# A change to a kernel

A Trainium2 kernel in raw Bass. Each change is traced through the code before it is run; then its result is given, and at the end why.

## The inputs

From the reference program:

~~~python
kernel_name = 'mk_metaformer_d1_conv_nhwc256_r2_c9ecb4'
~~~

The reference program's inputs, by name, type and shape:

~~~text
x: float32 [16, 32, 32, 128]
L0_conv_w1: float32 [1, 1, 128, 32]
L0_conv_b1: float32 [1, 1, 1, 32]
L0_conv_w2: float32 [3, 3, 128, 32]
L0_conv_b2: float32 [1, 1, 1, 32]
L0_conv_w3: float32 [1, 1, 128, 1]
L0_conv_b3: float32 [1, 1, 1, 1]
L0_ffn_W_gat: float32 [128, 16]
L0_ffn_att_src: float32 [4, 4]
L0_ffn_att_dst: float32 [4, 4]
L0_ffn_b_gat: float32 [16]
L0_ffn_ln_gamma: float32 [16]
L0_ffn_ln_beta: float32 [16]
L0_ffn_W1: float32 [4, 128, 256]
L0_ffn_b1: float32 [4, 256]
L0_ffn_W2: float32 [4, 256, 128]
L0_ffn_b2: float32 [4, 128]
L0_ffn_edge_index: int32 [2, 524288]
~~~

## The kernel

This version passes the check below. Parts that the changes do not touch are left out, as marked.

~~~python
from contextlib import ExitStack
import concourse.bass as bass
from concourse import mybir
F32, I32, BF16 = mybir.dt.float32, mybir.dt.int32, mybir.dt.bfloat16
ALU, ACT, AX = mybir.AluOpType, mybir.ActivationFunctionType, mybir.AxisListType
P = 128
N_IMG, IMG_H, IMG_W, C = 16, 32, 32, 128
M = N_IMG * IMG_H * IMG_W
E = 524288
HEADS, EXPERTS = 4, 4
HE = HEADS * EXPERTS
HID = 2 * C
GROUPS, IMGS = 4, 4
TILES = IMGS * IMG_H * IMG_W // P
CHUNK = 512
CHUNKS = TILES * P // CHUNK
TPC = CHUNK // P
PADH, PADW = IMG_H + 2, IMG_W + 2
QUAD = 32
TAPS = [(dy, dx) for dy in range(3) for dx in range(3)]
FFN_CHUNKS = M // CHUNK
ROW = E // P
SRC_BITS = 14
KEY_BIAS = 512
REAL_END, VALID_END = M, 2 * M
BLOCKS = ROW // P
LEVELS = 7
BANK_T = 4
# ... lines 29 to 38 stand in the diff
STEPS = P // (LANES * NODES)
TERMS = SLOTS + 1
TAIL_BUFS = 4
NEG = -1e30
ROUND_MAGIC = 12582912.0
def key_bits_as_float(j):
    import numpy as np
    return float(np.array((j + KEY_BIAS) << SRC_BITS, np.int32).view(np.float32))
def program(nc, x, w1, b1, w2, b2, w3, b3, w_gat, att_src, att_dst, b_gat, ln_gamma, ln_beta,
            ffn_w1, ffn_b1, ffn_w2, ffn_b2, edge_index, out):
    ctx = ExitStack()
    with ctx:
        def sb(name, shape, dt=F32):
            return ctx.enter_context(nc.sbuf_tensor(name, shape, dt))
        def ps(name, shape, dt=F32):
            return ctx.enter_context(nc.psum_tensor(name, shape, dt))
        def sem(name):
            return ctx.enter_context(nc.semaphore(name))
        def bc(ap, axis, shape):
            return ap.unsqueeze(axis).to_broadcast(shape)
        x1_dram = nc.dram_tensor("x1_dram", [M, C], F32).ap()
# ... lines 60 to 66 stand in the diff
        XG = sb("XG", [P, TILES * C])
        ARENA_A = sb("ARENA_A", [P, IMGS * PADH * PADW])
        ARENA_D = sb("ARENA_D", [P, IMGS * PADH * PADW])
        ARENA_Y = sb("ARENA_Y", [P, 4 * CHUNK])
# ... lines 71 to 73 left out
        Y = [ARENA_Y[:, i * CHUNK:(i + 1) * CHUNK].rearrange("p (t c) -> p t c", c=C) for i in range(2)]
        YT = [ARENA_Y[:, (2 + i) * CHUNK:(3 + i) * CHUNK] for i in range(2)]
        HH = ARENA_A[:, 0:8 * CHUNK].rearrange("p (m n) -> p m n", n=CHUNK)
        YE = ARENA_D[:, 0:TPC * CHUNK].rearrange("p (t n) -> p t n", n=CHUNK)
        zeros = XT[:, (GROUPS - 1) * TILES * P:(GROUPS - 1) * TILES * P + P * WIDTH]
        node_rows = XG[:, 0:P * WIDTH].rearrange("p (l f) -> p l f", f=WIDTH)
        def node4(arena, at):
            return arena[:, at:at + P * HEADS].rearrange("p (l g) -> p l g", g=HEADS)
        a_dst, run_max, denom = (node4(XG, P * WIDTH + i * P * HEADS) for i in range(3))
# ... lines 83 to 89 stand in the diff
            assert at[0] <= M
            return XT[:, at[0] - n:at[0]]
        slot_rows = [in_xt(NODES * TERMS * WIDTH).rearrange("p (c k w) -> p c k w", c=NODES, w=WIDTH)
# ... lines 93 to 105 stand in the diff
        sign_bits = sb("sign_bits", [P, 8], I32)
        cw1, cw1_blocks = sb("cw1", [P, QUAD]), sb("cw1_blocks", [QUAD, 4, QUAD])
        comp, comp_d = (KC[0:QUAD, i * 1024:i * 1024 + 4 * (P + 4)].rearrange("p (i n) -> p i n", i=4) for i in range(2))
        w3_row, rec_a, rec_b = (KC[:, 2048 + i * P:2048 + (i + 1) * P] for i in range(3))
# ... lines 110 to 120 left out
        key_counts, key_totals = sb("key_counts", [P, 2]), sb("key_totals", [P, 2])
        counts_f, counts_i = sb("counts_f", [1, 4]), sb("counts_i", [1, 4], I32)
        iota_i, iota_f = sb("iota_i", [P, 2 * P], I32), sb("iota_f", [P, 2 * P])
        piv_i, piv_f = sb("piv_i", [P, 3, PIVOTS], I32), sb("piv_f", [P, 2, PIVOTS])
        hot_hi, hot_lo = sb("hot_hi", [P, 2, 2 * P], BF16), sb("hot_lo", [P, 2, P], BF16)
        hist = sb("hist", [P, 2, P])
        cum = KC[:, 3584:3584 + 2 * P].rearrange("p (g l) -> p g l", l=P)
        hist_tot, hist_off = sb("hist_tot", [P, 2]), sb("hist_off", [P, 2])
        win_i, win_f, thresholds = sb("win_i", [P, 2 * P], I32), sb("win_f", [P, 2 * P]), sb("thresholds", [P, 2 * P])
        starts, degree, max_deg = sb("starts", [P, 2, P + 1]), sb("degree", [P, 2, P]), sb("max_deg", [P, 1])
        src_buf = [sb(f"src_buf{h}", [P, COLS], I32) for h in range(2)]
        row_buf = [KC[:, h * COLS * WIDTH:(h + 1) * COLS * WIDTH].rearrange("p (t f) -> p t f", f=WIDTH) for h in range(2)]
# ... lines 133 to 140 stand in the diff
        gate = node4(KC, 2560)
        gate_t = KC[:, 3072:3584].rearrange("p (x l) -> p x l", x=EXPERTS)
        TA = [ps(f"TA{i}", [P, CHUNK]) for i in range(2)]
        MB = [ps(f"MB{i}", [P, CHUNK]) for i in range(2)]
        Z = ps("Z", [P, 2, CHUNK])
        PF = [ps(f"PF{i}", [P, CHUNK]) for i in range(2)]
        H = MB[0][:, 0:2 * P].rearrange("p (g l) -> p g l", l=P)
        PO = MB[1]
        names = """weights_in consts edges_in x_in comp_pe comp_dve
            var_ready std_ready norm_ready y_ready xres_ready yt_ready yt_out step1_ready a1_out
            conv_stage dz_out relu_out step3_ready x1_ready node_ready node_out_done node_stored x1_stored
# ... lines 152 to 160 stand in the diff
            [sem(f"{n}{h}") for h in range(2)] for n in ("src_copied", "rows_gathered", "rows_stored"))
        slot_idx_ready, slots_gathered, slots_used, e_ready, e_exp = (
# ... lines 163 to 169 stand in the diff
        x1_chunks = x1_dram.rearrange("(s t p) c -> s p t c", t=TPC, p=P)
        out_chunks = out.rearrange("b h w c -> (b h w) c").rearrange("(s t p) c -> s p t c", t=TPC, p=P)
        exp_chunks = expert_dram.rearrange("(s t p) c -> s p t c", t=TPC, p=P)
        node_groups = node_dram.rearrange("(g t p) c -> g p t c", t=TILES, p=P)
        adst_groups = adst_dram.rearrange("(g t p) c -> g p t c", t=TILES, p=P)
        payload_cols = payload[0:E].rearrange("(c t q) f -> c q t f", t=COLS, q=P)
        key_windows = keys_dram.rearrange("(r w) -> r w", w=STRIDE)
        keys_t = KB[:, :].rearrange("q (p j) -> q j p", j=BLOCKS)
        by_head = lambda ap: ap.rearrange("p l (g x) -> p l g x", g=HEADS)
        N_WEIGHTS = 24
# ... lines 180 to 186 stand in the diff
        @block.sync
        def _(sp):
            sp.dma_start(x_tiles, x_groups[0]).then_inc(S["x_in"], 16)
            edge_rows = edge_index.rearrange("a (p f) -> a p f", p=P)
            sp.dma_start(KA[:, :].bitcast(I32), edge_rows[0]).then_inc(S["edges_in"], 16)
            sp.dma_start(KB[:, :].bitcast(I32), edge_rows[1]).then_inc(S["edges_in"], 16)
# ... lines 193 to 212 left out
            for dst, src in loads:
                sp.dma_start(dst, src, allow_slow_non_contiguous=True).then_inc(S["weights_in"], 16)
            assert len(loads) == N_WEIGHTS - 1
            sp.wait_ge(S["consts"], 1)
            sp.dma_start(payload[0:E].rearrange("(a p b) f -> p a (b f)", p=P, b=P),
                         bc(zeros, 1, [P, E // (P * P), P * WIDTH])).then_inc(S["zeros_stored"], 16)
            sp.dma_start(payload[E:E + SLOTS], zeros[0:SLOTS, 0:WIDTH]).then_inc(S["zeros_stored"], 16)
            for g in range(GROUPS):
                sp.wait_ge(S["x1_ready"], CHUNKS * (g + 1))
                sp.dma_start(x1_groups[g], x_tiles).then_inc(S["x1_stored"], 16)
                sp.wait_ge(S["node_out_done"], CHUNKS * (g + 1))
                sp.dma_start(node_groups[g], node_out[:, :, 0:WIDTH]).then_inc(S["node_stored"], 16)
                sp.dma_start(adst_groups[g], node_out[:, :, WIDTH:]).then_inc(S["node_stored"], 16)
                sp.wait_ge(S["x1_stored"], 16 * (g + 1))
                sp.wait_ge(S["y_ready"], 2 * CHUNKS * (g + 1))
                if g + 1 < GROUPS:
                    sp.dma_start(x_tiles, x_groups[g + 1]).then_inc(S["x_in"], 16)
            sp.wait_ge(S["node_stored"], 32 * GROUPS)
            sp.dma_start(node_rows, node_dram.rearrange("(p l) f -> p l f", l=P)).then_inc(S["nodes_in"], 16)
# ... lines 232 to 262 stand in the diff
        @block.gpsimd
        def _(pool):
            pool.memset(zeros, 0.0).then_inc(S["consts"], 1)
            pool.memset(ident[:, :], 0.0).then_inc(S["consts"], 1)
# ... lines 267 to 275 left out
            pool.iota(win_i[:, :], [[M, 2], [1, P]], KEY_BIAS, P).then_inc(S["consts"], 1)
            pool.memset(ARENA_A[:, :], 0.0).then_inc(S["consts"], 1)
            pool.memset(ARENA_D[:, :], 0.0).then_inc(S["consts"], 1)
            for n, dist in enumerate((1, 2, 1)):
                pool.wait_ge(S["swap_ready"], n + 1)
                for q in range(4):
                    a, b = QUAD * q, QUAD * (q ^ dist)
# ... lines 283 to 314 stand in the diff
                with pool.Fori(0, STEPS) as i:
                    for h in range(LANES):
                        pool.wait_ge(slot_idx_ready[h], r * (STEPS + 1) + i + 1)
                        pool.wait_ge(slots_used[h], r * STEPS + i + 1)
                        settled(pool)
# ... lines 320 to 330 stand in the diff
            pe.wait_ge(S["consts"], 11)
            pe.wait_ge(S["weights_in"], 16 * (N_WEIGHTS - 1))
            pe.transpose(TA[0][0:QUAD, 0:P], cw1[:, :], ident[:, :]).then_inc(S["comp_pe"], 1)
            for i in range(3):
# ... lines 335 to 338 left out
            for i in range(4):
                last = pe.transpose(MB[0][:, QUAD * i:QUAD * (i + 1)], comp[:, i, 0:P], ident[0:QUAD, 0:QUAD])
            last.then_inc(S["comp_pe"], 1)
            pe.wait_ge(S["comp_dve"], 8)
            def norm_step1(g):
                for k in range(CHUNKS + 1):
# ... lines 345 to 347 left out
                    if k >= 1:
# ... lines 349 to 351 left out
                        elif g:
                            pe.wait_ge(S["node_out_done"], g * CHUNKS)
                        pe.matmul(MB[j % 2][:, :], E1[:, :], YT[(n - 1) % 2], start=True, stop=True
                                  ).then_inc(S["step1_ready"], 1)
            def norm_nodes(g):
                for k in range(CHUNKS + 1):
# ... lines 358 to 360 left out
                    if k >= 1:
# ... lines 362 to 366 left out
                        for t in range(TPC):
                            tok = (j * TPC + t) * P
                            last = pe.matmul(MB[j % 2][:, t * P:t * P + 2 * HEADS + HE], XT[:, tok:tok + P],
                                             node_w[:, :], start=True, stop=True)
                        last.then_inc(S["node_ready"], 1)
            def transpose_chunk(n):
# ... lines 373 to 375 left out
                for t in range(TPC):
                    last = pe.transpose(TA[n % 2][:, t * P:(t + 1) * P], Y[n % 2][:, t, :], ident[:, :])
                last.then_inc(S["yt_ready"], 1)
            def convolution(g):
                pe.wait_ge(S["a1_out"], CHUNKS * (g + 1))
                for i in range(4):
# ... lines 382 to 386 left out
                    for half in range(2):
                        for t, (dy, dx) in enumerate(TAPS):
                            y0 = half * (IMG_H // 2) + dy
                            for q in range(IMGS):
# ... lines 391 to 394 left out
                                else:
                                    k0 = QUAD * (i - 1)
                                    last = pe.matmul(Z[QUAD * q:QUAD * (q + 1), half, :], cw2[k0:k0 + QUAD, t, :],
# ... lines 398 to 400 left out
            def step3(g):
                pe.wait_ge(S["relu_out"], g * 16 + 16)
                for c in range(CHUNKS):
# ... lines 404 to 406 left out
                    for t in range(TPC):
# ... lines 408 to 410 left out
                        last = pe.matmul(MB[j % 2][:, t * P:(t + 1) * P], ones[0:1, :], b3_row[:, :],
# ... lines 412 to 423 left out
            def experts(n):
                for m in range(8):
                    pe.wait_ge(S["hid_out"], n * 8 + m + 1)
                    pe.matmul(PF[m % 2][:, :], W1[:, m // 2, (m % 2) * P:(m % 2) * P + P],
                              XT[:, bass.ds(n * CHUNK, CHUNK)], start=True, stop=True).then_inc(S["hid_ready"], 1)
                pe.wait_ge(S["hid_out"], n * 8 + 10)
                for t in range(TPC):
                    pe.wait_ge(S["exp_out"], n * TPC + t + 1)
                    pe.matmul(Z[:, t % 2, :], ones[0:1, :], b2r[:, :], start=True, stop=False, skip_group_check=True)
                    for x_ in range(EXPERTS):
                        for kk in range(2):
                            last = pe.matmul(Z[:, t % 2, x_ * C:(x_ + 1) * C], HH[:, 2 * x_ + kk, t * P:(t + 1) * P],
                                             W2[:, 2 * x_ + kk, :], start=False, stop=True, skip_group_check=True)
                    last.then_inc(S["exp_ready"], 1)
            pe.wait_ge(S["yt_out"], NORMS)
            pe.wait_ge(S["rows_sorted"], 1)
            for n in range(EVACS):
                if n >= 2:
                    pe.wait_ge(S["keys_evacuated"], n - 1)
                for q in range(BANK_T):
                    j = BANK_T * n + q
                    last = pe.transpose(TA[n % 2][:, q * P:(q + 1) * P], KA[:, j * P:(j + 1) * P], ident[:, :])
                last.then_inc(S["keys_transposed"], 1)
            for t in range(PIVOTS):
                pe.wait_ge(S["hot_ready"], t + 1)
                for g in range(2):
                    last = pe.matmul(H[:, g, :], hot_hi[:, t % 2, g * P:(g + 1) * P], hot_lo[:, t % 2, :],
                                     start=t == 0 and g == 0, stop=t == PIVOTS - 1, skip_group_check=True)
                last.then_inc(S["hist_done"], 1)
            pe.wait_ge(S["hist_tot_ready"], 1)
# ... lines 454 to 461 stand in the diff
            for x_ in range(EXPERTS):
                last = pe.transpose(TA[0][:, x_ * P:(x_ + 1) * P], gate[:, :, x_], ident[:, :])
            last.then_inc(S["gate_tr"], 1)
        @block.scalar
        def _(act):
            act.wait_ge(S["consts"], 11)
            def norm_chunk(n, k):
                if n >= 2:
                    act.wait_ge(S["yt_ready"], n - 1)
                for t in range(TPC):
                    tt = TPC * k + t
                    last = act.activation(Y[n % 2][:, t, :], x_tiles[:, tt, :], ACT.Identity,
                                          scale=rstd[:, tt:tt + 1], bias=shift[:, tt:tt + 1])
                last.then_inc(S["y_ready"], 1)
            def norm_step1(g):
                act.wait_ge(S["norm_ready"], 2 * g + 1)
                for k in range(CHUNKS + 2):
                    n = g * 2 * CHUNKS + k
                    if k < CHUNKS:
                        norm_chunk(n, k)
                        for t in range(TPC):
                            tt = TPC * k + t
                            last = act.activation(x_tiles[:, tt, :], x_tiles[:, tt, :], ACT.Identity,
                                                  scale=rstd1[:, tt:tt + 1], bias=shift[:, tt:tt + 1])
                        last.then_inc(S["xres_ready"], 1)
# ... lines 487 to 540 left out
            def experts(n):
# ... lines 542 to 546 left out
                for t in range(TPC):
                    act.wait_ge(S["exp_ready"], n * TPC + t + 1)
                    act.activation(YE[:, t, :], Z[:, t % 2, :], ACT.Copy).then_inc(S["exp_out"], 1)
                act.wait_ge(S["exp_out"], 2 + (n + 1) * TPC)
# ... lines 551 to 554 left out
                               TA[n % 2][:, :].rearrange("p (q c) -> p q c", c=P), ACT.Copy
                               ).then_inc(S["keys_evacuated"], 1)
            act.sem_inc(S["hid_out"], 2)
            act.sem_inc(S["exp_out"], 2)
# ... lines 559 to 573 stand in the diff
            act.activation(tmp_a, tmp_a, ACT.Exp).then_inc(S["logits_exp"], 1)
            for s in range(FFN_CHUNKS):
                act.wait_ge(S["tail_done"], s + 1)
                act.dma_start(out_chunks[s], tail_x[s % TAIL_BUFS]).then_inc(tail_out[s % TAIL_BUFS], 16)
            for h in range(TAIL_BUFS):
                act.wait_ge(tail_out[h], 16 * (FFN_CHUNKS // TAIL_BUFS))
        @block.vector
        def _(dve):
            chain = [0]
            def link(ins):
                chain[0] += 1
                ins.then_inc(S["dve_chain"], 1)
                dve.wait_ge(S["dve_chain"], chain[0])
            tt, ts, stt, cp, red = (dve.tensor_tensor, dve.tensor_scalar, dve.scalar_tensor_tensor,
                                    dve.tensor_copy, dve.tensor_reduce)
            dve.wait_ge(S["consts"], 11)
            def normalise(n, eps):
                for t in range(TILES):
                    last = dve.bn_aggr(mean_var[:, t, :], bn[:, t, :])
# ... lines 593 to 599 left out
            def token_stats(g):
                dve.wait_ge(S["x_in"], 16 * (g + 1))
                for t in range(TILES):
                    last = dve.bn_stats(bn[:, t, :], x_tiles[:, t, :])
# ... lines 604 to 637 left out
            def make_keys():
# ... lines 639 to 658 left out
                for i, end in enumerate((REAL_END, VALID_END)):
                    link(ts(B, A, key_bits_as_float(end), 0.0, ALU.is_lt, ALU.add, accum_out=key_counts[:, i:i + 1]))
                dve.memset(counts_f[:, :], 0.0).then_inc(S["counted"], 1)
            def gather_count():
                dve.wait_ge(S["totals_ready"], 1)
# ... lines 664 to 670 stand in the diff
            def exchange(src, dst, run, stride, n=ROW):
                if 2 * run <= n:
                    def part(b, d, h):
                        return b.rearrange("p (b d g h j) -> p b d g h j", d=2, g=run // (2 * stride), h=2,
# ... lines 675 to 680 left out
                for d in turns:
                    tt(part(dst, d, 0), part(src, d, 0), part(src, d, 1), ALU.max if d else ALU.min)
                    last = tt(part(dst, d, 1), part(src, d, 0), part(src, d, 1), ALU.min if d else ALU.max)
# ... lines 684 to 746 left out
            for g in range(GROUPS):
# ... lines 748 to 750 left out
                for i in range(3):
                    dve.wait_ge(S["conv_stage"], g * 4 + i + 1)
                    if i == 0:
                        dve.wait_ge(S["a1_out"], CHUNKS * (g + 1))
                    for q in range(IMGS):
                        r = slice(QUAD * i, QUAD * (i + 1))
                        stt(DZ[r, q, 1:1 + IMG_H, 1:1 + IMG_W],
                            Z[QUAD * q:QUAD * (q + 1), :, :].rearrange("p h (a b) -> p (h a) b", b=IMG_W),
                            cb2[QUAD * q:QUAD * (q + 1), :], A1[r, q, 1:1 + IMG_H, 1:1 + IMG_W],
                            ALU.add, ALU.subtract).then_inc(S["dz_out"], 1)
                    sort_steps(7)
                for c in range(CHUNKS):
# ... lines 763 to 768 left out
                    for t in range(TPC):
                        last = dve.bn_stats(bn[:, TPC * c + t, :], x_tiles[:, TPC * c + t, :])
                link(last)
                dve.wait_ge(S["y_ready"], 2 * CHUNKS * g + CHUNKS)
                normalise(2 * g + 1, 1e-5)
                if g == 0:
                    gather_count()
                sort_steps(8)
            sort_steps(ROW)
# ... lines 778 to 783 stand in the diff
            link(ts(piv_i[:, 1, :], piv_i[:, 0, :], float(-KEY_BIAS), None, ALU.add))
            link(ts(piv_i[:, 0, :], piv_i[:, 1, :], 7, None, ALU.logical_shift_right))
            link(ts(piv_i[:, 2, :], piv_i[:, 1, :], P - 1, None, ALU.bitwise_and))
            link(cp(piv_f[:, 0, :], piv_i[:, 0, :]))
            link(cp(piv_f[:, 1, :], piv_i[:, 2, :]))
            for t in range(PIVOTS):
                if t >= 2:
                    dve.wait_ge(S["hist_done"], t - 1)
                ts(hot_hi[:, t % 2, :], iota_f[:, :], piv_f[:, 0, t:t + 1], None, ALU.is_equal)
                ts(hot_lo[:, t % 2, :], iota_f[:, 0:P], piv_f[:, 1, t:t + 1], None, ALU.is_equal
                   ).then_inc(S["hot_ready"], 1)
            dve.wait_ge(S["hist_done"], PIVOTS)
            link(cp(hist[:, :, :], H))
            for g in range(2):
                link(dve.tensor_tensor_scan(cum[:, g, :], ones[:, :], hist[:, g, :], 0.0, ALU.mult, ALU.add))
            cp(hist_tot[:, :], cum[:, :, P - 1]).then_inc(S["hist_tot_ready"], 1)
            dve.wait_ge(S["offsets_ready"], 1)
            link(cp(hist_off[:, :], PO[:, 0:2]))
# ... lines 802 to 832 stand in the diff
            link(red(n, PO[0:1, 0:P], AX.X, ALU.max))
            link(ts(n, n, 1.0 / SLOTS, 0.5 - 0.5 / SLOTS, ALU.mult, ALU.add))
# ... lines 835 to 849 stand in the diff
                    done[0] += 1
# ... lines 851 to 859 stand in the diff
                              ALU.is_ge))
                assert done[0] == ROUND_OPS
                waits_done()
                with dve.Fori(0, STEPS) as i:
                    step = r * STEPS + i
                    ops = [0]
                    def slot_link(ins):
                        ops[0] += 1
                        ins.then_inc(S["slot_chain"], 1)
                        dve.wait_ge(S["slot_chain"], step * SLOT_OPS + ops[0])
# ... lines 870 to 881 stand in the diff
                        slot_link(red(run_max[:, cols(h), :], exps[h].rearrange("p c k g -> p c g k"), AX.X, ALU.max))
# ... lines 883 to 894 stand in the diff
                                     bc(exps[h].rearrange("p c k g -> p (c k) g"), 3,
                                        [P, NODES * TERMS, HEADS, EXPERTS]), ALU.mult))
                        so_far = exps[h][:, :, SLOTS, :]
                        slot_link(tt(so_far, so_far, denom[:, cols(h), :], ALU.mult))
                        waits_done()
# ... lines 900 to 902 left out
                    for pair in range(0, LANES, 2):
                        weights(pair)
                        weights(pair + 1)
                        sums(pair)
                        dve.wait_ge(slots_used[pair], step + 2)
# ... lines 908 to 935 stand in the diff
            link(ts(node1[:, :], node1[:, :], 1.0 / HE, None, ALU.mult))
            link(tt(agg, agg, bc(node1[:, :], 2, [P, P, HE]), ALU.subtract))
            link(tt(tmp16, agg, agg, ALU.mult))
            link(red(node1[:, :], tmp16, AX.X, ALU.add))
            ts(node1[:, :], node1[:, :], 1.0 / HE, 1e-5, ALU.mult, ALU.add).then_inc(S["score_var"], 1)
# ... lines 941 to 956 left out
            tt(tmp_a, tmp_b, bc(node2[:, :], 2, [P, P, EXPERTS]), ALU.subtract).then_inc(S["logits_ready"], 1)
# ... lines 958 to 964 left out
            for s in range(FFN_CHUNKS):
                b = s % TAIL_BUFS
                dve.wait_ge(tail_in[b], 32 * (s // TAIL_BUFS + 1))
                for x_ in range(EXPERTS):
                    for t in range(TPC):
                        tile = TPC * s + t
                        last = stt(tail_x[b][:, t, :], tail_y[b][:, t, x_ * C:(x_ + 1) * C],
# ... lines 972 to 993 left out
~~~

## The check

Each version is built for the chip and then run in the instruction-level simulator with its race detector on. The run must end, and the outputs must be finite and agree with the reference within bounds. A version can fail by a data race, a semaphore race, a deadlock, NaN or inf, wrong values, a read of memory that it has not written, or a refusal by the build. The simulator fills memory that was never written with NaN and refuses most reads of bytes that still belong to an earlier tile. The race detector takes semaphore waits and drains, with what follows from them, as order. Queue order serves between TensorE's matmuls and transposes, except in the row-tile case below; on another engine it does not order a compute instruction's write after an earlier compute instruction's read, whatever the distance. It also counts as data races, when nothing orders them, two engines on one PSUM bank and 32-partition quadrant, reads included; two matmuls from different row tiles of one tiling mode into one bank and quadrant; and two Pool instructions in which different Q7 cores both read or both write the same 16 partitions, the cores being counted from each operand's start partition. A wait on an engine's compute instruction covers its earlier compute instructions. Most reads of SBUF or PSUM bytes last written under another tensor's name are refused, padding included.

## Change 1, to the kernel above

~~~diff
--- before.py
+++ after.py
@@ -29,10 +29,15 @@
 EVACS = BLOCKS // BANK_T
 STRIDE = 64
 PIVOTS = ROW // STRIDE
-WIN_COLS = 64
-WIN_BATCHES = P // WIN_COLS
+SHARE = 4
+SPAN = 2
+WINDOW = SPAN * STRIDE
+GROUPS_OF_NODES = 2 * P // SHARE
+WIN_COLS = 16
+WIN_BATCHES = GROUPS_OF_NODES // WIN_COLS
 WIDTH = HEADS + HE
 COLS = 16
+EARLY = 3
 SLOTS = 24
 NODES = 4
 LANES = 4
@@ -60,7 +65,7 @@
         expert_dram = nc.dram_tensor("expert_dram", [M, EXPERTS * C], F32).ap()
         node_dram = nc.dram_tensor("node_dram", [M, WIDTH], F32).ap()
         adst_dram = nc.dram_tensor("adst_dram", [M, HEADS], F32).ap()
-        keys_dram = nc.dram_tensor("keys_dram", [E], F32).ap()
+        keys_dram = nc.dram_tensor("keys_dram", [E + WINDOW], F32).ap()
         payload = nc.dram_tensor("payload", [E + SLOTS, WIDTH], F32).ap()
         KA, KB, KC = sb("KA", [P, ROW]), sb("KB", [P, ROW]), sb("KC", [P, ROW])
         XT = sb("XT", [P, M])
@@ -83,7 +88,6 @@
         agg = ARENA_D[:, TPC * CHUNK:TPC * CHUNK + P * HE].rearrange("p (l f) -> p l f", f=HE)
         tmp_a = node4(ARENA_D, TPC * CHUNK + P * HE)
         tmp_b = node4(ARENA_A, 8 * CHUNK)
-        e_last = node4(ARENA_Y, 0)
         at = [0]
         def in_xt(n):
             at[0] += n
@@ -93,13 +97,16 @@
                      for h in range(LANES)]
         e_buf = [in_xt(NODES * TERMS * HEADS) for h in range(LANES)]
         exps = [e.rearrange("p (c k g) -> p c k g", c=NODES, g=HEADS) for e in e_buf]
-        last_windows = [in_xt(NODES * STRIDE).rearrange("p (c w) -> p c w", w=STRIDE) for h in range(LANES)]
         msg = in_xt(NODES * TERMS * HE).rearrange("p (c k f) -> p c k f", c=NODES, f=HE)
         unused = in_xt(P * SLOTS).rearrange("p (l k) -> p l k", k=SLOTS)
         tmp16 = ARENA_A[:, 0:P * HE].rearrange("p (l f) -> p l f", f=HE)
         tail_y = [k[:, i * 2048:(i + 1) * 2048].rearrange("p (t n) -> p t n", n=CHUNK) for k in (KA, KB) for i in range(2)]
         tail_x = [KC[:, i * CHUNK:(i + 1) * CHUNK].rearrange("p (t c) -> p t c", c=C) for i in range(TAIL_BUFS)]
-        windows = [k[:, :].rearrange("p (c w) -> p c w", w=STRIDE) for k in (KA, KC)]
+        windows = [KA[:, i * 2048:(i + 1) * 2048].rearrange("p (c w) -> p c w", w=WINDOW) for i in range(2)]
+        below = KC[:, 1024:1024 + WIN_COLS * WINDOW].rearrange("p (c w) -> p c w", w=WINDOW)
+        win_at = KC[:, 3072:3072 + GROUPS_OF_NODES]
+        found = KC[:, 3200:3200 + WIN_COLS * SHARE].rearrange("p (c j) -> p c j", j=SHARE)
+        end_keys = KC[0:1, 3328:3328 + WINDOW]
         ident, ones = sb("ident", [P, P]), sb("ones", [P, P])
         before = sb("before", [P, P])
         signs, part_i = sb("signs", [P, 9]), sb("part_i", [P, 1], I32)
@@ -133,8 +140,8 @@
         last_row = sb("last_row", [P, WIDTH])
         slot_iota = sb("slot_iota", [P, SLOTS])
         slot_at, slot_end, slot_left = (ARENA_Y[:, 512 + i * P:512 + (i + 1) * P] for i in range(3))
-        slot_i = sb("slot_i", [P, 2, P + LANES * NODES], I32)
-        slot_idx = [sb(f"slot_idx{h}", [P, 2, NODES], I32) for h in range(LANES)]
+        slot_i = sb("slot_i", [P, P + LANES * NODES], I32)
+        slot_idx = [sb(f"slot_idx{h}", [P, NODES], I32) for h in range(LANES)]
         gat_par = sb("gat_par", [P, 3, HE])
         rank = KC[:, 2048:2560].rearrange("p (x l) -> p x l", x=EXPERTS)
         beat, node1, node2 = sb("beat", [P, P]), sb("node1", [P, P]), sb("node2", [P, P])
@@ -152,9 +159,10 @@
             zeros_stored hid_ready hid_out exp_ready exp_out exp_stored
             dve_chain counted counts_ready totals_ready
             swap_ready swapped rows_sorted keys_transposed keys_evacuated keys_stored sources_ready
-            hot_ready hist_done hist_tot_ready offsets_ready win_idx_ready starts_ready
-            boundary_in last_boundary_in last_starts_ready max_deg_ready max_deg_t rounds_ready
-            gpsimd_turns nodes_in merge_args merge_exps round_chain slot_chain vector_turns
+            hot_ready hist_done hist_tot_ready offsets_ready spread_ready spread_t window_rounds_ready win_idx_ready
+            windows_counted window_chain starts_ready end_keys_ready
+            boundary_ready max_deg_ready max_deg_t rounds_ready
+            gpsimd_turns nodes_in init_args init_exps round_chain slot_chain vector_turns
             score_var score_std logits_ready logits_exp gate_ready gate_tr tail_done""".split()
         S = {n: sem(n) for n in names}
         src_copied, rows_gathered, rows_stored = (
@@ -163,7 +171,7 @@
             [sem(f"{n}{h}") for h in range(LANES)]
             for n in ("slot_idx_ready", "slots_gathered", "slots_used", "e_ready", "e_exp"))
         tail_in, tail_out = ([sem(f"{n}{h}") for h in range(TAIL_BUFS)] for n in ("tail_in", "tail_out"))
-        win_in = [sem(f"win_in{i}") for i in range(WIN_BATCHES)]
+        win_in = [sem(f"win_in{i}") for i in range(2)]
         block = ctx.enter_context(nc.Block())
         x_groups = x.rearrange("b h w c -> (b h w) c").rearrange("(g t p) c -> g p t c", t=TILES, p=P)
         x1_groups = x1_dram.rearrange("(g t p) c -> g p t c", t=TILES, p=P)
@@ -180,7 +188,10 @@
         NORMS = GROUPS * 2 * CHUNKS
         def gather_trips(eng):
             eng.wait_ge(S["counts_ready"], 1)
-            return eng.value_load(counts_i[0:1, 0:1], min_val=1, max_val=ROW // (2 * COLS))
+            return eng.value_load(counts_i[0:1, 0:1], min_val=1, max_val=ROW // (2 * COLS) - EARLY)
+        def window_rounds(eng):
+            eng.wait_ge(S["window_rounds_ready"], 1)
+            return eng.value_load(counts_i[0:1, 2:3], min_val=1, max_val=E // WINDOW + 1)
         def slot_rounds(eng):
             eng.wait_ge(S["rounds_ready"], 1)
             return eng.value_load(counts_i[0:1, 1:2], min_val=1, max_val=-(-E // SLOTS))
@@ -232,31 +243,30 @@
             sp.dma_start(a_dst, adst_dram.rearrange("(p l) f -> p l f", l=P)).then_inc(S["nodes_in"], 16)
             sp.dma_start(last_row[:, :], node_dram[M - 1:M, :].to_broadcast([P, WIDTH])).then_inc(S["nodes_in"], 16)
             sp.wait_ge(S["rows_sorted"], 1)
-            sp.dma_start(keys_dram.rearrange("(p f) -> p f", p=P), KA[:, :]).then_inc(S["keys_stored"], 16)
-            trips = gather_trips(sp)
+            sp.dma_start(keys_dram[0:E].rearrange("(p f) -> p f", p=P), KA[:, :]).then_inc(S["keys_stored"], 16)
+            sp.wait_ge(S["end_keys_ready"], 1)
+            sp.dma_start(keys_dram[E:].unsqueeze(0), end_keys).then_inc(S["keys_stored"], 16)
             sp.wait_ge(S["zeros_stored"], 32)
             for h in range(2):
                 sp.sem_inc(rows_stored[h], 16)
+            def store_rows(trip):
+                for h in range(2):
+                    sp.wait_ge(rows_gathered[h], (trip + 1) * (16 * COLS))
+                    sp.dma_start(payload_cols[trip * 2 + h], row_buf[h][:, :, :]).then_inc(rows_stored[h], 16)
+            trips = gather_trips(sp)
+            with sp.Fori(0, EARLY) as i:
+                store_rows(i)
             with sp.Fori(0, trips) as i:
-                for h in range(2):
-                    sp.wait_ge(rows_gathered[h], (i + 1) * (16 * COLS))
-                    sp.dma_start(payload_cols[i * 2 + h], row_buf[h][:, :, :]).then_inc(rows_stored[h], 16)
-            sp.wait_ge(S["starts_ready"], 1)
-            sp.dma_start(starts[0:P - 1, 0, P:P + 1], starts[1:P, 0, 0:1],
-                         allow_slow_non_contiguous=True).then_inc(S["boundary_in"], 16)
-            sp.dma_start(starts[P - 1:P, 0, P:P + 1], key_totals[P - 1:P, 0:1]).then_inc(S["boundary_in"], 16)
+                store_rows(i + EARLY)
             def load_tail(s):
                 sp.dma_start(tail_y[s % TAIL_BUFS], exp_chunks[s]).then_inc(tail_in[s % TAIL_BUFS], 16)
                 sp.dma_start(tail_x[s % TAIL_BUFS], x1_chunks[s]).then_inc(tail_in[s % TAIL_BUFS], 16)
             for h in range(2):
-                sp.wait_ge(rows_stored[h], 16 + trips * 16)
+                sp.wait_ge(rows_stored[h], (1 + EARLY) * 16 + trips * 16)
+            sp.wait_ge(S["starts_ready"], 1)
             sp.wait_ge(S["exp_stored"], 16 + 16 * FFN_CHUNKS)
             for s in range(TAIL_BUFS):
                 load_tail(s)
-            sp.wait_ge(S["last_starts_ready"], 1)
-            sp.dma_start(starts[0:P - 1, 1, P:P + 1], starts[1:P, 1, 0:1],
-                         allow_slow_non_contiguous=True).then_inc(S["last_boundary_in"], 16)
-            sp.dma_start(starts[P - 1:P, 1, P:P + 1], key_totals[P - 1:P, 1:2]).then_inc(S["last_boundary_in"], 16)
             for s in range(TAIL_BUFS, FFN_CHUNKS):
                 sp.wait_ge(tail_out[s % TAIL_BUFS], 16 * (s // TAIL_BUFS))
                 load_tail(s)
@@ -283,32 +293,39 @@
                     pool.dma_start(KB[a:a + QUAD, :], KA[b:b + QUAD, :]).then_inc(S["swapped"], 16)
             def settled(eng):
                 eng.sem_inc(S["gpsimd_turns"], 1)
-            trips = gather_trips(pool)
-            pool.wait_ge(S["sources_ready"], 1)
-            pool.wait_ge(S["node_stored"], 32 * GROUPS)
-            with pool.Fori(0, trips) as i:
+            def gather_rows(trip):
                 for h in range(2):
-                    pool.wait_ge(rows_stored[h], 16 + i * 16)
+                    pool.wait_ge(rows_stored[h], 16 + trip * 16)
                     settled(pool)
-                    pool.tensor_copy(src_buf[h][:, :], KB[:, bass.ds(i * (2 * COLS) + h * COLS, COLS)].bitcast(I32)
+                    pool.tensor_copy(src_buf[h][:, :], KB[:, bass.ds(trip * (2 * COLS) + h * COLS, COLS)].bitcast(I32)
                                      ).then_inc(src_copied[h], 1)
-                    pool.wait_ge(src_copied[h], i + 1)
+                    pool.wait_ge(src_copied[h], trip + 1)
                     settled(pool)
                     for t in range(COLS):
                         pool.indirect_dma_start(
                             row_buf[h][:, t, :], None, node_dram,
                             bass.IndirectOffsetOnAxis(ap=src_buf[h][:, t:t + 1], axis=0)).then_inc(rows_gathered[h], 16)
-            pool.wait_ge(S["win_idx_ready"], 1)
-            pool.wait_ge(S["keys_stored"], 16)
+            pool.wait_ge(S["sources_ready"], 1)
+            pool.wait_ge(S["node_stored"], 32 * GROUPS)
+            with pool.Fori(0, EARLY) as i:
+                gather_rows(i)
+            pool.wait_ge(S["keys_stored"], 32)
+            with pool.Fori(0, window_rounds(pool)) as r:
+                pool.wait_ge(S["win_idx_ready"], r + 1)
+                for b in range(WIN_BATCHES):
+                    pool.wait_ge(S["windows_counted"], r * WIN_BATCHES + b + 1)
+                    settled(pool)
+                    for k in range(WIN_COLS):
+                        col = b * WIN_COLS + k
+                        pool.indirect_dma_start(
+                            windows[b % 2][:, k, :], None, key_windows,
+                            bass.IndirectOffsetOnAxis(ap=win_i[:, col:col + 1], axis=0)).then_inc(win_in[b % 2], 16)
+            trips = gather_trips(pool)
+            with pool.Fori(0, trips) as i:
+                gather_rows(i + EARLY)
             for h in range(2):
-                pool.wait_ge(rows_stored[h], 16 + trips * 16)
+                pool.wait_ge(rows_stored[h], (1 + EARLY) * 16 + trips * 16)
             settled(pool)
-            for b in range(WIN_BATCHES):
-                for k in range(WIN_COLS):
-                    col = b * WIN_COLS + k
-                    pool.indirect_dma_start(
-                        windows[b][:, k, :], None, key_windows,
-                        bass.IndirectOffsetOnAxis(ap=win_i[:, col:col + 1], axis=0)).then_inc(win_in[b], 16)
             pool.wait_ge(S["exp_ready"], TPC * FFN_CHUNKS)
             rounds = slot_rounds(pool)
             with pool.Fori(0, rounds) as r:
@@ -320,11 +337,7 @@
                         for t in range(NODES):
                             pool.indirect_dma_start(
                                 slot_rows[h][:, t, 0:SLOTS, :].rearrange("p k w -> p (k w)"), None, payload,
-                                bass.IndirectOffsetOnAxis(ap=slot_idx[h][:, 0, t:t + 1], axis=0)
-                            ).then_inc(slots_gathered[h], 16)
-                            pool.indirect_dma_start(
-                                last_windows[h][:, t, :], None, key_windows,
-                                bass.IndirectOffsetOnAxis(ap=slot_idx[h][:, 1, t:t + 1], axis=0)
+                                bass.IndirectOffsetOnAxis(ap=slot_idx[h][:, t:t + 1], axis=0)
                             ).then_inc(slots_gathered[h], 16)
         @block.tensor
         def _(pe):
@@ -454,8 +467,15 @@
             pe.matmul(PO[:, 0:2], before[:, :], hist_tot[:, :], start=True, stop=False, skip_group_check=True)
             pe.matmul(PO[:, 1:2], ones[:, :], hist_tot[:, 0:1], start=False, stop=True, skip_group_check=True
                       ).then_inc(S["offsets_ready"], 1)
+            pe.wait_ge(S["spread_ready"], 1)
+            pe.transpose(PO[0:1, 0:P], max_deg[:, 0:1], ident[:, :]).then_inc(S["spread_t"], 1)
             with pe.Fori(0, FFN_CHUNKS) as n:
                 experts(n)
+            pe.wait_ge(S["starts_ready"], 1)
+            for g in range(2):
+                last = pe.matmul(PO[0:P - 1, g:g + 1], ident[:, 1:P], starts[:, g, 0:1], start=g == 0, stop=g == 1,
+                                 skip_group_check=True)
+            last.then_inc(S["boundary_ready"], 1)
             pe.wait_ge(S["max_deg_ready"], 1)
             pe.transpose(PO[0:1, 0:P], max_deg[:, 0:1], ident[:, :]).then_inc(S["max_deg_t"], 1)
             pe.wait_ge(S["gate_ready"], 1)
@@ -559,15 +579,15 @@
             act.sem_inc(S["exp_stored"], 16)
             with act.Fori(0, FFN_CHUNKS) as n:
                 experts(n)
+            act.wait_ge(S["init_args"], 1)
+            act.activation(tmp_a, tmp_a, ACT.Exp)
+            act.activation(tmp_b, tmp_b, ACT.Exp).then_inc(S["init_exps"], 1)
             rounds = slot_rounds(act)
             with act.Fori(0, rounds) as r:
                 with act.Fori(0, STEPS) as i:
                     for h in range(LANES):
                         act.wait_ge(e_ready[h], r * STEPS + i + 1)
                         act.activation(e_buf[h], e_buf[h], ACT.Exp).then_inc(e_exp[h], 1)
-            act.wait_ge(S["merge_args"], 1)
-            act.activation(tmp_a, tmp_a, ACT.Exp)
-            act.activation(tmp_b, tmp_b, ACT.Exp).then_inc(S["merge_exps"], 1)
             act.wait_ge(S["score_var"], 1)
             act.activation(node1[:, :], node1[:, :], ACT.Sqrt).then_inc(S["score_std"], 1)
             act.wait_ge(S["logits_ready"], 1)
@@ -664,7 +684,7 @@
                 link(cp(key_totals[:, :], MB[0][:, 0:2]))
                 n = counts_f[0:1, 0:1]
                 per = 2 * COLS * P
-                link(ts(n, key_totals[0:1, 0:1], 1.0 / per, 0.5 - 0.5 / per, ALU.mult, ALU.add))
+                link(ts(n, key_totals[0:1, 0:1], 1.0 / per, 0.5 - 0.5 / per - EARLY, ALU.mult, ALU.add))
                 link(ts(n, n, ROUND_MAGIC, None, ALU.add))
                 link(ts(n, n, -ROUND_MAGIC, 1.0, ALU.add, ALU.max))
                 cp(counts_i[0:1, 0:1], n).then_inc(S["counts_ready"], 1)
@@ -778,6 +798,7 @@
             dve.wait_ge(S["keys_evacuated"], EVACS)
             ts(KB[:, :].bitcast(I32), KB[:, :].bitcast(I32), (1 << SRC_BITS) - 1, None, ALU.bitwise_and
                ).then_inc(S["sources_ready"], 1)
+            dve.memset(end_keys, key_bits_as_float(VALID_END)).then_inc(S["end_keys_ready"], 1)
             link(cp(iota_f[:, :], iota_i[:, :]))
             link(ts(thresholds[:, :].bitcast(I32), win_i[:, :], SRC_BITS, None, ALU.logical_shift_left))
             link(ts(piv_i[:, 0, :], KA[:, ::STRIDE].bitcast(I32), SRC_BITS, None, ALU.logical_shift_right))
@@ -802,31 +823,57 @@
             for g in range(2):
                 link(stt(cum[:, g, :], cum[:, g, :], hist_off[:, g:g + 1], hist[:, g, :], ALU.add, ALU.subtract))
             link(ts(win_f[:, :], cum[:, :, :].rearrange("p g l -> p (g l)"), -1.0, 0.0, ALU.add, ALU.max))
-            cp(win_i[:, :], win_f[:, :]).then_inc(S["win_idx_ready"], 1)
+            shared = lambda ap: ap.rearrange("p (c j) -> p c j", j=SHARE)
+            first_win = shared(win_f[:, :])[:, :, 0]
+            link(cp(win_at, first_win))
+            link(tt(win_i[:, 0:GROUPS_OF_NODES], shared(win_f[:, :])[:, :, SHARE - 1], first_win, ALU.subtract))
+            red(max_deg[:, :], win_i[:, 0:GROUPS_OF_NODES], AX.X, ALU.max).then_inc(S["spread_ready"], 1)
+            dve.wait_ge(S["spread_ready"], 1)
+            cp(win_i[:, 0:GROUPS_OF_NODES], win_at).then_inc(S["win_idx_ready"], 1)
+            dve.wait_ge(S["spread_t"], 1)
+            n = counts_f[0:1, 2:3]
+            link(red(n, PO[0:1, 0:P], AX.X, ALU.max))
+            link(ts(n, n, 1.0 / SPAN, 0.5 + 0.5 / SPAN, ALU.mult, ALU.add))
+            link(ts(n, n, ROUND_MAGIC, None, ALU.add))
+            link(ts(n, n, -ROUND_MAGIC, 1.0, ALU.add, ALU.max))
+            cp(counts_i[0:1, 2:3], n).then_inc(S["window_rounds_ready"], 1)
+            counted = hist[:, :, :].rearrange("p g l -> p (g l)")
+            link(dve.memset(counted, 0.0))
+            dve.sem_inc(S["windows_counted"], 2)
+            WINDOW_OPS = WIN_BATCHES * (2 * SHARE + 1) + 2
+            with dve.Fori(0, window_rounds(dve)) as r:
+                done = [0]
+                def window_link(ins):
+                    done[0] += 1
+                    ins.then_inc(S["window_chain"], 1)
+                    dve.wait_ge(S["window_chain"], r * WINDOW_OPS + done[0])
+                for b in range(WIN_BATCHES):
+                    dve.wait_ge(win_in[b % 2], r * (WIN_BATCHES // 2 * 16 * WIN_COLS) + (b // 2 + 1) * 16 * WIN_COLS)
+                    cols = slice(WIN_COLS * SHARE * b, WIN_COLS * SHARE * (b + 1))
+                    for j in range(SHARE):
+                        window_link(tt(below, windows[b % 2], bc(shared(thresholds[:, cols])[:, :, j], 2,
+                                                                 [P, WIN_COLS, WINDOW]), ALU.is_lt))
+                        window_link(red(found[:, :, j], below, AX.X, ALU.add))
+                    dve.sem_inc(S["windows_counted"], 1)
+                    window_link(tt(shared(counted[:, cols]), shared(counted[:, cols]), found, ALU.add))
+                window_link(ts(win_at, win_at, float(SPAN), float(E // STRIDE), ALU.add, ALU.min))
+                window_link(cp(win_i[:, 0:GROUPS_OF_NODES], win_at))
+                assert done[0] == WINDOW_OPS
+                dve.sem_inc(S["win_idx_ready"], 1)
+            for g in range(2):
+                cp(starts[:, g, P:P + 1], key_totals[:, g:g + 1])
+                last = stt(shared(starts[:, g, 0:P]),
+                           bc(shared(win_f[:, g * P:(g + 1) * P])[:, :, 0], 2, [P, P // SHARE, SHARE]), float(STRIDE),
+                           shared(hist[:, g, :]), ALU.mult, ALU.add)
+            last.then_inc(S["starts_ready"], 1)
             dve.wait_ge(S["nodes_in"], 48)
-            dve.wait_ge(S["yt_ready"], NORMS)
-            dve.wait_ge(S["step1_ready"], GROUPS * CHUNKS)
-            link(tt(run_max, node_rows[:, :, 0:HEADS], a_dst, ALU.add))
-            link(tt(e_last, bc(last_row[:, 0:HEADS], 1, [P, P, HEADS]), a_dst, ALU.add))
-            link(stt(run_max, run_max, 0.2, run_max, ALU.mult, ALU.max))
-            link(stt(e_last, e_last, 0.2, e_last, ALU.mult, ALU.max))
-            link(dve.memset(denom, 1.0))
-            link(cp(agg, node_rows[:, :, HEADS:]))
-            link(cp(slot_iota[:, :], iota_f[:, 0:SLOTS]))
-            link(dve.memset(slot_i[:, :, :], 0))
-            link(cp(slot_i[:, 1, 0:P], win_i[:, P:2 * P]))
-            for b in range(WIN_BATCHES):
-                dve.wait_ge(win_in[b], 16 * WIN_COLS)
-                w = windows[b]
-                cols = slice(WIN_COLS * b, WIN_COLS * (b + 1))
-                link(tt(w, w, bc(thresholds[:, cols], 2, [P, WIN_COLS, STRIDE]), ALU.is_lt))
-                link(red(hist[:, 0, cols], w, AX.X, ALU.add))
-            first_starts = lambda g: stt(starts[:, g, 0:P], win_f[:, g * P:(g + 1) * P], float(STRIDE), hist[:, g, :],
-                                         ALU.mult, ALU.add)
-            first_starts(0).then_inc(S["starts_ready"], 1)
-            dve.wait_ge(S["starts_ready"], 1)
-            dve.wait_ge(S["boundary_in"], 32)
-            link(tt(degree[:, 0, :], starts[:, 0, 1:P + 1], starts[:, 0, 0:P], ALU.subtract))
+            link(tt(tmp_a, node_rows[:, :, 0:HEADS], a_dst, ALU.add))
+            link(tt(tmp_b, bc(last_row[:, 0:HEADS], 1, [P, P, HEADS]), a_dst, ALU.add))
+            link(stt(tmp_a, tmp_a, 0.2, tmp_a, ALU.mult, ALU.max))
+            link(stt(tmp_b, tmp_b, 0.2, tmp_b, ALU.mult, ALU.max))
+            dve.wait_ge(S["boundary_ready"], 1)
+            link(cp(starts[0:P - 1, :, P], PO[0:P - 1, 0:2]))
+            link(tt(degree[:, :, :], starts[:, :, 1:P + 1], starts[:, :, 0:P], ALU.subtract))
             red(max_deg[:, :], degree[:, 0, :], AX.X, ALU.max).then_inc(S["max_deg_ready"], 1)
             dve.wait_ge(S["max_deg_t"], 1)
             n = counts_f[0:1, 1:2]
@@ -835,15 +882,31 @@
             link(ts(n, n, ROUND_MAGIC, None, ALU.add))
             link(ts(n, n, -ROUND_MAGIC, 1.0, ALU.add, ALU.max))
             cp(counts_i[0:1, 1:2], n).then_inc(S["rounds_ready"], 1)
+            link(ts(beat[:, :], degree[:, 1, :], 0.5, -2 * NEG, ALU.is_gt, ALU.mult))
+            link(ts(beat[:, :], beat[:, :], NEG, None, ALU.add))
+            link(tt(tmp_b, tmp_b, bc(beat[:, :], 2, [P, P, HEADS]), ALU.min))
+            link(tt(run_max, tmp_a, tmp_b, ALU.max))
+            link(tt(tmp_a, tmp_a, run_max, ALU.subtract))
+            tt(tmp_b, tmp_b, run_max, ALU.subtract).then_inc(S["init_args"], 1)
+            dve.wait_ge(S["init_exps"], 1)
+            per_head = [P, P, HEADS, EXPERTS]
+            link(tt(tmp_b, tmp_b, bc(degree[:, 1, :], 2, [P, P, HEADS]), ALU.mult))
+            link(tt(denom, tmp_a, tmp_b, ALU.add))
+            link(tt(by_head(agg), by_head(node_rows[:, :, HEADS:]), bc(tmp_a, 3, per_head), ALU.mult))
+            dve.wait_ge(S["exp_ready"], TPC * FFN_CHUNKS)
+            link(tt(by_head(tmp16), by_head(bc(last_row[:, HEADS:], 1, [P, P, HE])), bc(tmp_b, 3, per_head),
+                    ALU.mult))
+            link(tt(agg, agg, tmp16, ALU.add))
+            link(cp(slot_iota[:, :], iota_f[:, 0:SLOTS]))
+            link(dve.memset(slot_i[:, P:], 0))
             link(cp(slot_at[:, :], starts[:, 0, 0:P]))
             link(tt(slot_end[:, :], slot_at[:, :], degree[:, 0, :], ALU.add))
             rounds = slot_rounds(dve)
-            dve.wait_ge(S["exp_ready"], TPC * FFN_CHUNKS)
             for h in range(LANES):
                 dve.sem_inc(slots_used[h], 1)
             def waits_done():
                 dve.sem_inc(S["vector_turns"], 1)
-            ROUND_OPS, SLOT_OPS = 5, LANES * 9
+            ROUND_OPS, SLOT_OPS = 5, LANES * 7
             with dve.Fori(0, rounds) as r:
                 done = [0]
                 def round_link(ins):
@@ -851,9 +914,9 @@
                     ins.then_inc(S["round_chain"], 1)
                     dve.wait_ge(S["round_chain"], r * ROUND_OPS + done[0])
                 round_link(tt(node1[:, :], slot_end[:, :], slot_at[:, :], ALU.min))
-                round_link(cp(slot_i[:, 0, 0:P], node1[:, :]))
+                round_link(cp(slot_i[:, 0:P], node1[:, :]))
                 for h in range(LANES):
-                    cp(slot_idx[h][:, :, :], slot_i[:, :, h * NODES:(h + 1) * NODES]).then_inc(slot_idx_ready[h], 1)
+                    cp(slot_idx[h][:, :], slot_i[:, h * NODES:(h + 1) * NODES]).then_inc(slot_idx_ready[h], 1)
                 round_link(tt(slot_left[:, :], slot_end[:, :], slot_at[:, :], ALU.subtract))
                 round_link(ts(slot_at[:, :], slot_at[:, :], float(SLOTS), None, ALU.add))
                 round_link(tt(unused, bc(slot_iota[:, :], 1, [P, P, SLOTS]), bc(slot_left[:, :], 2, [P, P, SLOTS]),
@@ -870,12 +933,13 @@
                     by_slot = [P, NODES, SLOTS, HEADS]
                     cols = lambda h: bass.ds(i * (LANES * NODES) + h * NODES, NODES)
                     def weights(h):
-                        dve.wait_ge(slots_gathered[h], (step + 1) * (32 * NODES))
-                        ts(slot_idx[h][:, :, :], slot_i[:, :, bass.ds(i * (LANES * NODES) + (LANES + h) * NODES, NODES)],
+                        dve.wait_ge(slots_gathered[h], (step + 1) * (16 * NODES))
+                        ts(slot_idx[h][:, :], slot_i[:, bass.ds(i * (LANES * NODES) + (LANES + h) * NODES, NODES)],
                            0.0, None, ALU.add).then_inc(slot_idx_ready[h], 1)
                         e = exps[h][:, :, 0:SLOTS, :]
                         slot_link(tt(e, slot_rows[h][:, :, 0:SLOTS, 0:HEADS], bc(a_dst[:, cols(h), :], 2, by_slot), ALU.add))
                         slot_link(stt(e, e, 0.2, e, ALU.mult, ALU.max))
+                        ts(slot_rows[h][:, :, SLOTS, HEADS:], agg[:, cols(h), :], 0.0, None, ALU.add)
                         ts(exps[h][:, :, SLOTS, :], run_max[:, cols(h), :], 0.0, None, ALU.add)
                         slot_link(stt(e, bc(unused[:, cols(h), :], 3, by_slot), NEG, e, ALU.mult, ALU.add))
                         waits_done()
@@ -883,12 +947,6 @@
                         tt(exps[h], exps[h], bc(run_max[:, cols(h), :], 2, [P, NODES, TERMS, HEADS]), ALU.subtract
                            ).then_inc(e_ready[h], 1)
                     def sums(h):
-                        ts(slot_rows[h][:, :, SLOTS, HEADS:], agg[:, cols(h), :], 0.0, None, ALU.add)
-                        w = last_windows[h]
-                        slot_link(tt(w, w, bc(thresholds[:, bass.ds(i * (LANES * NODES) + h * NODES + P, NODES)], 2,
-                                              [P, NODES, STRIDE]), ALU.is_lt))
-                        waits_done()
-                        slot_link(red(hist[:, 1, cols(h)], w, AX.X, ALU.add))
                         dve.wait_ge(e_exp[h], step + 1)
                         split = lambda ap: ap.rearrange("p c k (g x) -> p (c k) g x", g=HEADS)
                         slot_link(tt(split(msg), split(slot_rows[h][:, :, :, HEADS:]),
@@ -908,28 +966,9 @@
                         sums(pair + 1)
                         dve.wait_ge(slots_used[pair + 1], step + 2)
                     assert ops[0] == SLOT_OPS
-            first_starts(1).then_inc(S["last_starts_ready"], 1)
-            dve.wait_ge(S["last_starts_ready"], 1)
-            dve.wait_ge(S["last_boundary_in"], 32)
-            link(tt(degree[:, 1, :], starts[:, 1, 1:P + 1], starts[:, 1, 0:P], ALU.subtract))
-            link(ts(beat[:, :], degree[:, 1, :], 0.5, -2 * NEG, ALU.is_gt, ALU.mult))
-            link(ts(beat[:, :], beat[:, :], NEG, None, ALU.add))
-            link(tt(e_last, e_last, bc(beat[:, :], 2, [P, P, HEADS]), ALU.min))
-            link(tt(tmp_b, run_max, e_last, ALU.max))
-            link(tt(tmp_a, run_max, tmp_b, ALU.subtract))
-            tt(tmp_b, e_last, tmp_b, ALU.subtract).then_inc(S["merge_args"], 1)
-            dve.wait_ge(S["merge_exps"], 1)
-            per_head = [P, P, HEADS, EXPERTS]
-            link(tt(tmp_b, tmp_b, bc(degree[:, 1, :], 2, [P, P, HEADS]), ALU.mult))
-            link(tt(denom, denom, tmp_a, ALU.mult))
-            link(tt(denom, denom, tmp_b, ALU.add))
             link(ts(denom, denom, 1e-16, None, ALU.add))
             link(dve.reciprocal(denom, denom))
-            link(tt(tmp_a, tmp_a, denom, ALU.mult))
-            link(tt(tmp_b, tmp_b, denom, ALU.mult))
-            tt(by_head(tmp16), by_head(bc(last_row[:, HEADS:], 1, [P, P, HE])), bc(tmp_b, 3, per_head), ALU.mult)
-            link(tt(by_head(agg), by_head(agg), bc(tmp_a, 3, per_head), ALU.mult))
-            link(tt(agg, agg, tmp16, ALU.add))
+            link(tt(by_head(agg), by_head(agg), bc(denom, 3, per_head), ALU.mult))
             par = lambda k: bc(gat_par[:, k, :], 1, [P, P, HE])
             link(tt(agg, agg, par(0), ALU.add))
             link(red(node1[:, :], agg, AX.X, ALU.add))
~~~

### Trace

1. The hunks in order.
 - Constants: SHARE 4, SPAN 2, WINDOW 128, 64 node groups, WIN_COLS 16, 4 batches, EARLY 3.
 - `keys_dram` grows by 128 elements.
 - `e_last` and `last_windows` go. `windows` become two 2048-column halves of KA. `below`, `win_at`, `found` and `end_keys` lie in KC.
 - `slot_i` and `slot_idx` lose a dimension. Semaphore names change, and `win_in` is used per parity.
 - `window_rounds` is new, and the `gather_trips` range shrinks.
 - SP: stores the end keys, splits the row stores, drops the boundary DMAs.
 - Pool: early gathers, a window loop, then the remaining gathers. The slot loop has one gather per node.
 - PE: a spread transpose and boundary matmuls in PO.
 - ACT: the two Exp calls move before the slot loop.
 - DVE: the trip count, `end_keys`, the window search, starts, initial softmax state, slot loop and final merge.

2. KC space. `row_buf` takes 0:640, `below` 1024:3072, `win_at` 3072:3136, `found` 3200:3264, `end_keys` 3328:3456, `cum` 3584:3840. None overlap. `gate_t` (3072:3584) and `rank` come later on DVE, behind links. Could `gate_t` overwrite `end_keys` under SP's DMA? Pool gathers windows only after `keys_stored` reaches 32, and DVE waits for those gathers, so the DMA has ended.

3. KA. The windows are written from Pool after `pool.wait_ge(S["keys_stored"], 32)`. Both SP stores post there, so only the full sum passes; the Trainium skill's DMA page says intermediate values prove nothing, and none is used. PE's reads of KA end before `keys_evacuated`, and DVE's strided pivot read is linked before `win_idx_ready`. KA is free.

4. Bounds of the window gather. `key_windows` has (524288+128)/64 = 8194 rows. `win_at` is capped at 8192, and a gather of 128 elements from there covers rows 8192 and 8193, exactly the end keys. Their value is the key of 32768, above every threshold (at most 32767), so they count as zero. The wide-row gather has the form already used on `payload`.

5. Window round count. A group needs spread+1 windows of 64, two a round. The formula rounds spread/2 + 0.75: 0 gives 1, 1 gives 1, 2 gives 2, 3 gives 2, which is the ceiling. Clamping 8191+2 to 8192 rereads end keys only, so nothing is counted twice. Starts become 64*first window + count, and the windows before the first hold only smaller keys.

6. Handshake. DVE gives `windows_counted` 2. Batch 0 needs 1, batch 1 needs 2, batch 2 needs 3 (after batch 0 is counted), batch 3 needs 4. In round 1 batch 0 needs 5, so three batches are done, batch 2 with the same half among them. Each batch posts 256: `win_in[0]` reads 256, 512, then 768 in round 1; DVE waits r*512 + (b//2+1)*256, the same. Only one batch per semaphore is in flight. DVE rewrites `win_i` after all four waits, so no gather still reads offsets.

7. `WINDOW_OPS` = 4*9+2 = 38. Each batch links 8 compare/reduce operations and one add, then two at the end: 38. `sem_inc` on `windows_counted` follows a linked reduce, hence a completed read. `win_idx_ready` gets its first count from the cp, and its sequencer increments come only after gathers that required that count. Order is fixed.

8. `max_deg` and PO. The red posts `spread_ready`; DVE waits for it before overwriting `win_i`. PE transposes into PO after DVE's linked read of `hist_off`. DVE reads PO after `spread_t`. Boundary matmuls wait for `starts_ready`, which covers that read. `max_deg` is rewritten after `spread_t`. No bank collision is seen; experts use PF and Z.

9. Boundary matmul. `ident[:, 1:P]` as stationary gives out[m] = starts[m+1] for m = 0..126. Column 0 starts the group and clears the bits of all four quadrants; column 1 then finds a clear bit and overwrites, as the Trainium skill's PSUM page describes. Partition 127 keeps `key_totals` in `starts[:, g, P]`; the cp to partitions 0:127 comes after several links. The values are whole numbers up to 524288 times one.

10. Trips. With n keys the count is ceil(n/4096)-3, at least 1; EARLY adds 3. The last index is at most 127: KB columns end at 4096 and `payload_cols` at 255. `rows_stored` ends at 16+(3+trips)*16, matching both waits. SP's priming increment needs only DVE's `end_keys_ready` and the zero stores, so Pool's early loop cannot stall on a cycle.

11. Removed waits `yt_ready` and `step1_ready` guarded ARENA_Y. `e_last` is gone; `slot_at` and its neighbours in ARENA_Y are written after `exp_ready` is full, which PE reaches after all those norms. `run_max` and `denom` lie in XG 3072:4096; `nodes_in` is issued after `x1_stored` and `y_ready`, which closes the x_tiles readers.

12. Early writes of `tmp_a` (ARENA_D 4096:4608) and `tmp_b` (ARENA_A 4096:4608): do they meet HH or YE? HH ends at 4096 and YE at 2048. Convolution readers precede `node_out_done`, hence `nodes_in`. `tmp16` overlaps HH but is written after `exp_ready`. `agg` occupies 2048:4096 of ARENA_D, outside YE.

13. Cycle check. DVE waits `boundary_ready`, PE posts it after experts, which need ACT only. ACT then waits `init_args`, which DVE posts after `max_deg_t`; PE posts that after `max_deg_ready`. `rounds_ready` comes before. No cycle.

14. Initial state: run_max = max(self, last), denom = ea + deg*eb, agg likewise, with `tmp_b` at -1e30 where the degree is 0, so Exp gives 0. The loop rescales both through the SLOTS term; the final division alone remains. Denominator is at least about 1, so no NaN.

15. Slot loop. Four links in `weights`, and two of the old nine removed from `sums`: 7 per lane. The hidden lines 900-902 are untouched; the old total implies one link there. `slot_rows[..., SLOTS, HEADS:]` is now written in `weights`, outside the gather's 0:SLOTS, and covered by later links; the `agg` it reads was finished before the `slots_used` wait. Gather count is 4*16 = 64 per step, equal to 16*NODES. `slot_i` ends at 112+28+4 = 144, its size; the padding is memset.

16. Tail loads into KA, KB and KC 0:2048 wait for `rows_stored` and `starts_ready`; the latter covers all reads of `windows` and `below`.

17. No fault was found. The riskiest new access is the reuse of KA as window buffers, closed by `keys_stored` at 32 and `windows_counted`. Remaining doubt lies in unseen lines and in builder limits on registers. The forecast is a pass.

Verdict before the run: it passes the check (chance of passing: 80 in 100).

### Result

The version passed the check.

## Why change 1 passed

A near version failed with a data race:

~~~text
RaceCondition: Single-core race (core 0)
READ(XT) without proper synchronization with prior op WRITE(XT) which is DVE instruction #1496, but this READ is only synchronized with DVE instructions through #1494.
Prior Instruction I-6890 : DVE TensorScalarPtr out=[dt.float32@XT_set+484:[[16384, 128], [500, 4], [1, 16]]] in=[dt.float32@ARENA_D_set:R[DVE_tmp_6897][[4624, 128], [1, 64]], 0] op0=AluOpType.add reverse0=False op1=AluOpType.bypass reverse1=False apply_transpose=False is_tensor_scalar_addr=False is_scalar_tensor_tensor=False is_tensor_tensor_scan=False negate_second_output=False 
[cut]
~~~

From that version to this one:

~~~diff
--- before.py
+++ after.py
@@ -940,4 +940,5 @@
                         slot_link(tt(e, slot_rows[h][:, :, 0:SLOTS, 0:HEADS], bc(a_dst[:, cols(h), :], 2, by_slot), ALU.add))
                         slot_link(stt(e, e, 0.2, e, ALU.mult, ALU.max))
+                        ts(slot_rows[h][:, :, SLOTS, HEADS:], agg[:, cols(h), :], 0.0, None, ALU.add)
                         ts(exps[h][:, :, SLOTS, :], run_max[:, cols(h), :], 0.0, None, ALU.add)
                         slot_link(stt(e, bc(unused[:, cols(h), :], 3, by_slot), NEG, e, ALU.mult, ALU.add))
@@ -947,5 +948,4 @@
                            ).then_inc(e_ready[h], 1)
                     def sums(h):
-                        ts(slot_rows[h][:, :, SLOTS, HEADS:], agg[:, cols(h), :], 0.0, None, ALU.add)
                         dve.wait_ge(e_exp[h], step + 1)
                         split = lambda ap: ap.rearrange("p c k (g x) -> p (c k) g x", g=HEADS)
~~~

The most fragile place is the SLOTS term of `slot_rows`, which carries the running `agg` into each weighted sum. The change removes the `last_windows` compare and reduce from `sums`. Their `slot_link` calls used to stand between the copy of `agg` and the multiply that reads it.

In this version the copy stands in `weights`. After it comes `slot_link(stt(e, bc(unused...), NEG, e, ...))`, which increments `slot_chain` and waits for it. By the check's rule, a wait on an engine's compute instruction covers its earlier compute instructions, so the copy is complete before `sums` starts.

The near version kept the copy in `sums`, followed only by `dve.wait_ge(e_exp[h], step + 1)`. That wait goes through ACT to `e_ready[h]`, posted before the copy, so it cannot cover it.

The message fits. The write at `XT_set+484`, 4 runs of 16 elements with step 500, is lane 0, because rows are 20 wide and 24 * 20 + 4 = 484, with 64 values from `ARENA_D_set`. It is DVE #1496, while the read is synchronized only through #1494. The reader is cut off; it is likely the `msg` multiply. The Trainium skill's VectorE page also says that the DRAIN does not make a same-engine read after write safe. The near version on a chip: not run.

The trace in hindsight. The forecast was right. Step 15 decided it: it put the copy in `weights` and found it "covered by later links", though it did not name the weakness of the `e_exp` wait, and step 17 ranked the KA reuse as riskier.

Step 10 is false in "SP's priming increment needs only DVE's `end_keys_ready` and the zero stores": SP must also pass its earlier waits, among them `node_stored` at 32 * GROUPS = 128 and `rows_sorted`. The conclusion survives, since these do not depend on the early gathers.

Step 13 rested partly on left-out ACT lines ("which need ACT only"), and step 15 took its link in the hidden lines from the old total. The pass settles, for the simulator, the doubts about unseen lines and registers.

To carry over. When linked instructions are deleted between a VectorE write and a VectorE read, check that some remaining wait is met only after that write is complete, or that an explicit drain stands between the two; a wait through another engine that was triggered before the write does not cover it.
